# A change to a kernel

A Trainium2 kernel in raw Bass. Each change is traced through the code before it is run; then its result is given, and at the end why.

## The inputs

From the reference program:

~~~python
kernel_name = 'mk_hybrid_d2_jaxref_r8_49b8dd'
~~~

The reference program's inputs, by name, type and shape:

~~~text
L0_attn_a_x: float32 [4, 256, 256]
L0_attn_a_Wq: float32 [256, 256]
L0_attn_a_Wk: float32 [256, 256]
L0_attn_a_Wv: float32 [256, 256]
L0_attn_a_Wg: float32 [256, 256]
L0_attn_a_Wp: float32 [256, 256]
L0_attn_b_norm_scale: float32 [256]
L0_attn_b_conv_w: float32 [256, 1, 4]
L0_attn_b_conv_b: float32 [256]
L0_attn_b_in_proj_w: float32 [768, 256]
L0_attn_b_dt_bias: float32 [256]
L0_attn_b_head_mix: float32 [16, 16]
L0_attn_b_out_proj_w: float32 [256, 256]
L0_ffn_w_gate: float32 [256, 8]
L0_ffn_w1: float32 [8, 256, 512]
L0_ffn_w3: float32 [8, 256, 512]
L0_ffn_w2: float32 [8, 512, 256]
L1_attn_a_W_qkv: float32 [768, 256]
L1_attn_a_b_qkv: float32 [768]
L1_attn_a_W_out: float32 [256, 256]
L1_attn_a_b_out: float32 [256]
L1_attn_b_Wq: float32 [256, 2048]
L1_attn_b_Wk: float32 [256, 2048]
L1_attn_b_Wv: float32 [256, 2048]
L1_attn_b_Wa: float32 [256, 2048]
L1_attn_b_ba: float32 [2048]
L1_attn_b_Wb: float32 [256, 16]
L1_attn_b_bb: float32 [16]
L1_attn_b_Wg: float32 [256, 2048]
L1_attn_b_Wo: float32 [2048, 256]
L1_attn_b_qconv_w: float32 [2048, 4]
L1_attn_b_qconv_b: float32 [2048]
L1_attn_b_kconv_w: float32 [2048, 4]
L1_attn_b_kconv_b: float32 [2048]
L1_attn_b_vconv_w: float32 [2048, 4]
L1_attn_b_vconv_b: float32 [2048]
L1_attn_b_ln_g: float32 [128]
L1_attn_b_ln_b: float32 [128]
L1_ffn_w_ln1: float32 [256]
L1_ffn_wq: float32 [256, 256]
L1_ffn_bq: float32 [256]
L1_ffn_wk: float32 [256, 256]
L1_ffn_bk: float32 [256]
L1_ffn_wv: float32 [256, 256]
L1_ffn_bv: float32 [256]
L1_ffn_wo: float32 [256, 256]
L1_ffn_w_ln2: float32 [256]
L1_ffn_w_router: float32 [256, 8]
L1_ffn_w_gate_e: float32 [8, 256, 176]
L1_ffn_w_up_e: float32 [8, 256, 176]
L1_ffn_w_down_e: float32 [8, 176, 256]
L1_ffn_w_sh_gate: float32 [256, 704]
L1_ffn_w_sh_up: float32 [256, 704]
L1_ffn_w_sh_down: float32 [704, 256]
L1_ffn_w_sh_eg: float32 [256, 1]
~~~

## The kernel

This version passes the check below. Parts that the changes do not touch are left out, as marked.

~~~python
import numpy as np
import concourse.bass as bass
from concourse import mybir
from contextlib import ExitStack
FP32 = mybir.dt.float32
PART = mybir.dt.float32r
BF16 = mybir.dt.bfloat16
ALU = mybir.AluOpType
ACT = mybir.ActivationFunctionType
AX = mybir.AxisListType
P = 128
B, T, D = 4, 256, 256
# ... lines 13 to 17 left out
E = 8
# ... lines 19 to 22 left out
class Chain:
    def __init__(self, engine, sem):
        self.engine, self.sem, self.count, self.base = engine, sem, 0, 0
    def then(self, instruction):
        self.count += 1
        instruction.then_inc(self.sem, 1)
        self.engine.wait_ge(self.sem, self.base + self.count)
class Core:
    def __init__(self, nc, ctx, args):
        self.nc, self.a = nc, args
        self.stages = 0
        def sb(name, shape, dt=FP32):
            return ctx.enter_context(nc.sbuf_tensor(name, shape, dt))
        self.X = sb("X", [P, NT, D])
        self.XN = sb("XN", [P, NT, D])
        self.XT = sb("XT", [P, KD, N])
        self.ident = sb("ident", [P, P])
        self.PS = ctx.enter_context(nc.psum_tensor("PS", [P, 8, NB], FP32))
# ... lines 41 to 46 left out
        self.sem_ids = [sem.num for sem in self.pool]
# ... lines 48 to 61 left out
        I = EXPERT
# ... lines 63 to 70 left out
class Stage:
    def __init__(self, core, name):
        self.core, self.nc, self.name = core, core.nc, name
# ... lines 74 to 77 left out
    def sb(self, name, shape, dt=FP32):
        return self.ctx.enter_context(self.nc.sbuf_tensor(f"{name}_{self.tag}", shape, dt))
    def sem(self, name):
        s = self.core.pool[len(self.sems)]
        self.sems.append(s)
        return s
# ... lines 84 to 87 left out
def setup(core):
    nc, s = core.nc, Stage(core, "setup")
    x_in, filled = s.sem("x_in"), s.sem("filled")
    with nc.Block() as block:
        @block.sync
        def _(sp):
            sp.dma_start(core.X[:], core.a["L0_attn_a_x"].rearrange("b (i p) d -> p (b i) d", p=P)).then_inc(x_in, 16)
            sp.wait_ge(x_in, 16)
        @block.gpsimd
        def _(pool):
            nc.gpsimd.memset(core.pad[:], 0.0).then_inc(filled, 1)
            nc.gpsimd.memset(core.ident[:], 0.0).then_inc(filled, 1)
# ... lines 100 to 105 left out
def finish(core, out):
    nc, s = core.nc, Stage(core, "finish")
    stored = s.sem("stored")
    with nc.Block() as block:
        @block.sync
        def _(sp):
            sp.dma_start(out.rearrange("b (i p) d -> p (b i) d", p=P), core.X[:]).then_inc(stored, 16)
            sp.wait_ge(stored, 16)
    s.end()
class Norm:
    def __init__(self, core, s, layer=True, rms_eps=None, weight=None, hidden=None, scratch=None):
        self.core, self.layer, self.rms_eps, self.weight = core, layer, rms_eps, weight
# ... lines 118 to 128 left out
        (self.w_in, self.stat_d, self.root_d, self.scale_d, self.tile_v, self.tile_a, self.turned, self.moved_v,
         self.moved_a, self.residual_d, self.chain) = (s.sem("n_" + x) for x in (
# ... lines 131 to 147 left out
        nc, mv, XT, PS = self.core.nc, self.mv, self.core.XT, self.core.PS
# ... lines 149 to 194 left out
        nc, mv, XT, PS = self.core.nc, self.mv, self.core.XT, self.core.PS
# ... lines 196 to 224 left out
        nc, PS = self.core.nc, self.core.PS
# ... lines 226 to 239 left out
    def residual(self, act):
        nc = self.core.nc
        for i in range(NT):
            nc.scalar.activation(self.core.XN[:, i, :], self.src[:, i, :], ACT.Identity, bias=self.shift[:, 0, i:i + 1],
                                 scale=self.scale[:, 0, i:i + 1]).then_inc(self.residual_d, 1)
def linear_attention(core):
    nc, a, X, XT, PS = core.nc, core.a, core.X, core.XT, core.PS
    s = Stage(core, "linattn")
    names = ["Wq", "Wk", "Wg", "Wv", "Wp"]
    W = s.sb("W", [P, 5, KD, D])
    FT = s.sb("FT", [P, 3, KD, N])
    V = s.sb("V", [P, NT, D])
    ST = s.sb("ST", [P, 2, 2, T])
    OT = s.sb("OT", [P, KD, N])
    w_in, mm, ev, v_mm, v_ev, s_mm, s_ev, o_mm, o_ev, y_mm, masked, y_ev = (s.sem(n) for n in (
        "w_in", "mm", "ev", "v_mm", "v_ev", "s_mm", "s_ev", "o_mm", "o_ev", "y_mm", "masked", "y_ev"))
    norm = Norm(core, s, rms_eps=float(np.finfo(np.float32).eps))
    JOBS = [(i, m, n) for i in range(3) for m in range(KD) for n in range(NH)]
    NJ = len(JOBS)
    with nc.Block() as block:
        @block.sync
        def _(sp):
            for i, name in enumerate(names):
                sp.dma_start(W[:, i], a["L0_attn_a_" + name].rearrange("(k p) n -> p k n", p=P)).then_inc(w_in, 16)
# ... lines 264 to 266 left out
        def _(pe):
# ... lines 268 to 270 left out
            for g, (i, m, n) in enumerate(JOBS):
                if g >= 4:
                    pe.wait_ge(ev, g - 3)
                for k in range(KD):
                    last = nc.tensor.matmul(PS[:, g % 4, :], W[:, i, k, m * P:(m + 1) * P],
                                            XT[:, k, n * NB:(n + 1) * NB], start=(k == 0), stop=(k == KD - 1))
                last.then_inc(mm, 1)
            for i in range(NT):
                if i >= 4:
                    pe.wait_ge(v_ev, i - 3)
                for k in range(KD):
                    last = nc.tensor.matmul(PS[:, 4 + i % 4, 0:D], XT[:, k, i * P:(i + 1) * P],
                                            W[:, 3, k, :], start=(k == 0), stop=(k == KD - 1))
# ... lines 284 to 297 left out
            for b in range(B):
# ... lines 299 to 303 left out
                for m in range(KD):
                    nc.tensor.matmul(PS[:, 2 + b % 2, m * T:(m + 1) * T], V[:, 2 * b, m * P:(m + 1) * P],
                                     ST[:, b % 2, 0, :], start=True, stop=False)
                    last = nc.tensor.matmul(PS[:, 2 + b % 2, m * T + P:(m + 1) * T],
                                            V[:, 2 * b + 1, m * P:(m + 1) * P],
                                            ST[:, b % 2, 1, P:T], start=False, stop=True)
                last.then_inc(o_mm, 1)
            for i in range(NT):
# ... lines 312 to 314 left out
                for k in range(KD):
                    last = nc.tensor.matmul(PS[:, 4 + i % 4, 0:D], OT[:, k, i * P:(i + 1) * P],
                                            W[:, 4, k, :], start=(k == 0), stop=(k == KD - 1))
                last.then_inc(y_mm, 1)
        @block.scalar
        def _(act):
# ... lines 321 to 328 left out
            for b in range(B):
# ... lines 330 to 332 left out
                nc.scalar.copy(ST[:, b % 2, 0, :], PS[:, b % 2, 0:T])
                nc.scalar.copy(ST[:, b % 2, 1, P:T], PS[:, b % 2, T + P:2 * T]).then_inc(s_ev, 1)
        @block.gpsimd
        def _(pool):
            for b in range(B):
                pool.wait_ge(s_ev, b + 1)
                for j in range(2):
                    v = ST[:, b % 2, j, j * P:(j + 1) * P]
# ... lines 341 to 344 left out
        def _(dve):
# ... lines 346 to 354 left out
            for i in range(NT):
                dve.wait_ge(y_mm, i + 1)
                nc.vector.tensor_tensor(X[:, i, :], PS[:, 4 + i % 4, 0:D], X[:, i, :],
                                        ALU.add).then_inc(y_ev, 1)
    s.end()
def top2(core, s, dve, c, p, rank):
# ... lines 361 to 367 left out
    for r in range(2):
        c.then(nc.vector.tensor_reduce(m[:], src[:], AX.X, ALU.max))
        c.then(nc.vector.tensor_tensor(eq[:], src[:], bc(m), ALU.is_equal))
        c.then(nc.vector.tensor_tensor(eq[:], eq[:], rank[:].unsqueeze(1).broadcast_to([P, NT, E]), ALU.mult))
        c.then(nc.vector.tensor_reduce(m[:], eq[:], AX.X, ALU.max))
# ... lines 373 to 377 left out
class Routing:
    def __init__(self, core, s, weighted, room=None):
        self.core, self.weighted = core, weighted
        self.TILES = SLOTS // P
# ... lines 382 to 390 left out
        self.before = s.sb("before", [P, P], BF16)
# ... lines 392 to 407 left out
        self.lo = s.sb("lo", [P, 2 * NT])
        self.value = s.sb("value", [P, 2 * NT])
        if room is None:
            room = s.sb("room", [P, 2 * NT * ((3 + weighted) * t + 1)])[:]
# ... lines 412 to 421 stand in the diff
        (self.chain_p, self.consts, self.pick_d, self.sum_mm, self.slot_d, self.owner_d, self.entry_d, self.spread_d,
         self.table_mm, self.token_d) = (s.sem("r_" + x) for x in (
             "chain_p", "consts", "pick_d", "sum_mm", "slot_d", "owner_d", "entry_d", "spread_d", "table_mm", "token_d"))
    def constants(self, pool):
        nc, t = self.core.nc, self.TILES
        c = Chain(pool, self.chain_p)
        nc.gpsimd.memset(self.ones[:], 1.0)
        nc.gpsimd.memset(self.lower[:], float(P))
        c.then(nc.gpsimd.memset(self.before[:], 1.0))
        nc.gpsimd.affine_select(out=self.before[:], in_=self.before[:], compare_op=ALU.is_ge, fill=0.0, base=-1,
# ... lines 432 to 437 stand in the diff
                       allow_small_or_imprecise_dtypes=True)
        nc.gpsimd.iota(self.own[:], [[1, 1]], base=N * self.weighted, channel_multiplier=1,
                       allow_small_or_imprecise_dtypes=True).then_inc(self.consts, 1)
    def ranks(self, pe):
        nc, PS = self.core.nc, self.core.PS
# ... lines 443 to 451 left out
    def table(self, pe, spread):
        nc, PS = self.core.nc, self.core.PS
        w = (1 + self.weighted) * self.TILES
        pe.wait_ge(self.entry_d, 1)
        for j in range(2 * NT):
            pe.wait_ge(self.spread_d, j // NT + 1)
# ... lines 458 to 466 stand in the diff
            nc.vector.memset(self.rank[:, e:e + 1], float(E - e))
            last = nc.vector.memset(self.edges[:, e:e + 1], float(P * e))
        c.then(last)
    def choose(self, dve, c, prob):
        nc = self.core.nc
        c.then(nc.vector.tensor_reduce(self.mx[:], prob[:], AX.X, ALU.add))
# ... lines 473 to 477 left out
        c.then(nc.vector.tensor_reduce(self.weight[:], self.chosen[:], AX.X, ALU.add))
    def place(self, dve, c):
        nc, PS, t = self.core.nc, self.core.PS, self.TILES
# ... lines 481 to 484 left out
        c.then(nc.vector.tensor_reduce(self.count[:], PS[:, 6, 0:NT * E].rearrange("p (i e) -> p e i", e=E), AX.X, ALU.add))
        c.then(nc.vector.tensor_tensor(self.over[:], self.count[:].unsqueeze(2).broadcast_to([P, E, E]),
                                       self.edges[:].unsqueeze(1).broadcast_to([P, E, E]), ALU.is_gt))
        c.then(nc.vector.tensor_reduce(self.used[:], self.over[:], AX.X, ALU.add))
        c.then(nc.vector.tensor_tensor(self.over[:], self.lower[:], self.used[:].unsqueeze(1).broadcast_to([P, E, E]), ALU.mult))
        c.then(nc.vector.tensor_reduce(base[:], self.over[:], AX.X, ALU.add))
# ... lines 491 to 494 left out
        c.then(nc.vector.tensor_reduce(self.where[:].rearrange("p (r i) -> p r i", r=2), self.chosen[:], AX.X, ALU.add))
        c.then(nc.vector.tensor_tensor(self.at_least, by_slot(self.where).broadcast_to([P, 2 * NT, t + 1]),
                                       self.tile_at[:].unsqueeze(1).broadcast_to([P, 2 * NT, t + 1]), ALU.is_ge))
        c.then(nc.vector.tensor_reduce(self.tiles_up[:], self.at_least, AX.X, ALU.add))
        c.then(nc.vector.scalar_tensor_tensor(self.lo[:], self.tiles_up[:], -float(P), self.where[:], ALU.mult, ALU.add))
    def spread(self, dve, spread, half):
        nc = self.core.nc
        h = slice(half * NT, (half + 1) * NT)
        nc.vector.tensor_tensor(spread[:, h], self.lane[:].unsqueeze(1).broadcast_to([P, NT, P]),
# ... lines 504 to 511 left out
        if self.weighted:
            last = nc.vector.tensor_tensor(self.entry[:, :, 1], self.in_tile,
                                           over(self.weight[:].rearrange("p r i -> p (r i)")), ALU.mult)
        last.then_inc(self.entry_d, 1)
    def owners(self, dve, c):
# ... lines 517 to 524 stand in the diff
        if self.weighted:
            nc.vector.tensor_copy(self.share[:], PS[:, 6, P + t:P + 2 * t])
        c.then(nc.vector.tensor_tensor(self.token_f[:], PS[:, 6, P:P + t], self.own[:].broadcast_to([P, t]), ALU.add))
        nc.vector.tensor_copy(self.token[:], self.token_f[:]).then_inc(self.token_d, 1)
def moe(core, a="L0_ffn_"):
    nc, args, X, XN, XT, PS = core.nc, core.a, core.X, core.XN, core.XT, core.PS
    EW = core.EW
    I = EXPERT
    MI = I // P
    TILES = SLOTS // P
# ... lines 535 to 540 left out
    XS = s.sb("XS", [P, TILES, D])
    spread = s.sb("spread", [P, 2 * NT, P])
# ... lines 543 to 547 left out
    g_in, r_mm, tanh_d, sub_d, exp_d, chain_v, base_out, rows_out, x_back = (s.sem(n) for n in (
        "g_in", "r_mm", "tanh_d", "sub_d", "exp_d", "chain_v", "base_out", "rows_out", "x_back"))
# ... lines 550 to 553 left out
    xt_mm, xk_d, gate_mm, up_mm, silu_d, h_d, ht_mm, ht_d, dn_mm, y_ev = (s.sem(n) for n in (
        "xt_mm", "xk_d", "gate_mm", "up_mm", "silu_d", "h_d", "ht_mm", "ht_d", "dn_mm", "y_ev"))
    norm = Norm(core, s)
    routing = Routing(core, s, 1)
    token = routing.token
    rows = core.rows[0:N].rearrange("(i p) d -> p i d", p=P)
    sums = core.sums[0:N].rearrange("(i p) d -> p i d", p=P)
    with nc.Block() as block:
        @block.sync
        def _(sp):
            sp.dma_start(WG[:], args[a + "w_gate"].rearrange("(k p) e -> p k e", p=P)).then_inc(g_in, 16)
            sp.dma_start(sums, X[:]).then_inc(base_out, 16)
            core.load_experts(sp)
            norm.rows_ready(sp)
            sp.dma_start(rows, XN[:]).then_inc(rows_out, 16)
            sp.wait_ge(g_in, 16)
            sp.wait_ge(added, 16 * TILES * (layer_no + 1))
            sp.dma_start(X[:], sums).then_inc(x_back, 16)
            sp.wait_ge(x_back, 16)
        @block.gpsimd
        def _(pool):
# ... lines 575 to 577 left out
            routing.constants(pool)
            pool.wait_ge(core.zeroed, 32)
            pool.wait_ge(rows_out, 16)
            pool.wait_ge(routing.token_d, 1)
# ... lines 582 to 593 left out
        def _(pe):
            norm.tensor(pe)
            norm.ready(pe)
            pe.wait_ge(g_in, 16)
            for i in range(NT):
                for k in range(KD):
                    last = nc.tensor.matmul(PS[:, 7, i * E:(i + 1) * E], XT[:, k, i * P:(i + 1) * P],
# ... lines 601 to 608 stand in the diff
                if t:
                    pe.wait_ge(xk_d, t)
                for k in range(KD):
                    last = nc.tensor.transpose(PS[:, 0, k * P:(k + 1) * P], XS[:, t, k * P:(k + 1) * P], core.ident[:])
# ... lines 613 to 630 left out
            def turn_hidden(t):
# ... lines 632 to 634 left out
                for k in range(MI):
                    last = nc.tensor.transpose(PS[:, 1, k * P:(k + 1) * P], H[:, t % 2, k * P:(k + 1) * P], core.ident[:])
# ... lines 637 to 661 left out
        def _(act):
            norm.scalar(act)
            act.wait_ge(r_mm, 1)
            nc.scalar.activation(logit[:], PS[:, 7, 0:NT * E].rearrange("p (i e) -> p i e", e=E), ACT.Tanh,
                                 scale=1.0 / SOFTCAP).then_inc(tanh_d, 1)
            act.wait_ge(sub_d, 1)
            nc.scalar.activation(prob[:], logit[:], ACT.Exp, scale=SOFTCAP).then_inc(exp_d, 1)
            def answer(t):
                act.wait_ge(dn_mm, t + 1)
                nc.scalar.activation(XS[:, t], PS[:, 6 + t % 2, 0:D], ACT.Copy,
                                     scale=routing.share[:, t:t + 1]).then_inc(y_ev, 1)
            act.wait_ge(routing.token_d, 1)
# ... lines 674 to 682 left out
        def _(dve):
            norm.vector(dve)
            c = Chain(dve, chain_v)
            routing.tables(dve, c)
            dve.wait_ge(tanh_d, 1)
            c.then(nc.vector.tensor_reduce(mx[:], logit[:], AX.X, ALU.max))
            nc.vector.tensor_tensor(logit[:], logit[:], mx[:].unsqueeze(2).broadcast_to([P, NT, E]),
                                    ALU.subtract).then_inc(sub_d, 1)
            dve.wait_ge(exp_d, 1)
            routing.choose(dve, c, prob)
            routing.place(dve, c)
            routing.spread(dve, spread, 0)
            routing.entries(dve, c)
            routing.spread(dve, spread, 1)
            routing.owners(dve, c)
            routing.tokens(dve, c)
# ... lines 699 to 722 left out
def conv_scan(core):
    nc, a, X, XN, XT, PS = core.nc, core.a, core.X, core.XN, core.XT, core.PS
# ... lines 725 to 731 left out
    flat = lambda t: t[:].rearrange("p k n -> p (k n)")
# ... lines 733 to 754 left out
    w_in, c_in, ready, conv_d, xc_d, mm, dt_ev, rot_v, rot_s, g_ev, sp1, dt_d, clip_d, exp_d, cexp, fin, mix_mm, mix_d, y_mm, y_ev, chain_v, chain_p, swap_d, res_d = (
        s.sem(n) for n in (
            "w_in", "c_in", "ready", "conv_d", "xc_d", "mm", "dt_ev", "rot_v", "rot_s", "g_ev", "sp1", "dt_d", "clip_d",
            "exp_d", "cexp", "fin", "mix_mm", "mix_d", "y_mm", "y_ev", "chain_v", "chain_p", "swap_d", "res_d"))
# ... lines 759 to 763 left out
    TILES = KD * NH
    GBANK = lambda g: 4 + g % 4 if g >= 3 * TILES else g % 4
    CUM = XP[:].rearrange("p k b t -> p (k b t)")[:, 0:KD * N]
    with nc.Block() as block:
# ... lines 768 to 783 left out
        def _(pool):
# ... lines 785 to 799 left out
            nc.gpsimd.tensor_tensor(X[:], X[:], XN[:], ALU.add).then_inc(res_d, 1)
        @block.vector
        def _(dve):
# ... lines 803 to 849 left out
            nc.vector.tensor_tensor(flat(VR), flat(VR), flat(DT), ALU.mult).then_inc(dt_d, 1)
# ... lines 851 to 857 left out
            dve.wait_ge(exp_d, 1)
            c.then(nc.vector.tensor_tensor(flat(VR), flat(VR), flat(DT), ALU.mult))
            c.then(nc.vector.tensor_tensor_scan(CUM, KEEP[:], flat(VR), 0.0, ALU.mult, ALU.add))
            dve.wait_ge(exp_d, 2)
# ... lines 862 to 868 left out
            dve.wait_ge(exp_d, 3)
            c.then(nc.vector.tensor_tensor(chunks(A1), chunks(A1), ck(7).unsqueeze(2).broadcast_to([P, ROWS * C, CH]),
                                           ALU.mult))
            nc.vector.tensor_tensor(flat(VR), flat(VR), flat(A1), ALU.add).then_inc(fin, 1)
# ... lines 873 to 878 left out
            dve.wait_ge(res_d, 1)
# ... lines 880 to 884 left out
        def _(act):
# ... lines 886 to 898 left out
            nc.scalar.activation(flat(A2), flat(A2), ACT.Exp, scale=-1.0).then_inc(sp1, 1)
            act.wait_ge(chain_p, 3)
            act.wait_ge(sp1, 1)
            nc.scalar.activation(flat(A2), flat(A2), ACT.Ln, bias=ONE[:]).then_inc(sp1, 1)
            act.wait_ge(clip_d, 1)
            act.wait_ge(dt_d, 1)
            nc.scalar.activation(flat(DT), flat(A2), ACT.Exp).then_inc(exp_d, 1)
            act.wait_ge(exp_d, 1)
            nc.scalar.activation(flat(A2), flat(A2), ACT.Exp, scale=-1.0).then_inc(exp_d, 1)
# ... lines 908 to 910 left out
            nc.scalar.activation(flat(A1), flat(A1), ACT.Exp, scale=-1.0).then_inc(exp_d, 1)
# ... lines 912 to 952 left out
def softmax_attention(core, q, k, v, bq, bk, bv, wo, bo, rope, swapped, dst, **norm_args):
    nc, XT, PS = core.nc, core.XT, core.PS
# ... lines 955 to 959 left out
    W = s.sb("W", [P, 4, KD, D])
# ... lines 961 to 980 left out
    warm = s.sb("warm", [P, 1])
    q_in, k_in, v_in, b_in, consts, mm, ev, kr_d, half_d, km_d, v_mm, v_ev, chain_v, chain_p, swap_d, bo_d = (
        s.sem(n) for n in (
            "q_in", "k_in", "v_in", "b_in", "consts", "mm", "ev", "kr_d", "half_d", "km_d", "v_mm", "v_ev", "chain_v",
            "chain_p", "swap_d", "bo_d"))
    s_mm, max_d, exp_d, t_mm, ta_d, tv_d, o_mm, oc_d, back_mm, on_d, ot_mm, ot_d, y_mm, y_ev = (
        s.sem(n) for n in (
# ... lines 988 to 1005 left out
    with nc.Block() as block:
        @block.sync
        def _(sp):
            norm.sync(sp)
            row = lambda t: t.rearrange("(o n) -> o n", o=1).broadcast_to([P, D])
            load = lambda i, w, sem: sp.dma_start(W[:, i], w.rearrange("(k p) n -> p k n", p=P)).then_inc(sem, 16)
# ... lines 1012 to 1032 left out
        def _(pool):
# ... lines 1034 to 1037 left out
            nc.gpsimd.tensor_copy(IB[:], core.ident[:]).then_inc(consts, 1)
# ... lines 1039 to 1041 left out
            if rope is not None:
                for i, sem in enumerate((q_in, k_in)):
                    pool.wait_ge(sem, QK_IN if i == 0 else 16)
# ... lines 1045 to 1056 left out
        def _(pe):
# ... lines 1058 to 1088 left out
            def mask(g, r):
                if g:
                    pe.wait_ge(exp_d, ROWS * (g - 1) + r + 1)
# ... lines 1092 to 1103 left out
            def turn(g, r):
                u = ROWS * g + r
                pe.wait_ge(exp_d, u + 1)
# ... lines 1107 to 1183 left out
        def _(act):
# ... lines 1185 to 1187 left out
            nc.scalar.activation(warm[:], core.ident[:, 0:1], ACT.Exp)
# ... lines 1189 to 1203 left out
            def exps(g, r):
# ... lines 1205 to 1211 left out
                last.then_inc(exp_d, 1)
# ... lines 1213 to 1230 left out
        def _(dve):
            norm.vector(dve)
            c = Chain(dve, chain_v)
            c.then(nc.vector.tensor_reduce(HALF[:], core.ident[:].rearrange("p (r e d) -> p e r d", e=2, d=HD), AX.XY,
                                           ALU.add))
            nc.vector.tensor_scalar(HALF[:], HALF[:], float(HD) ** -0.5, None, ALU.mult).then_inc(half_d, 1)
# ... lines 1237 to 1271 left out
            def peak(g, r):
# ... lines 1273 to 1276 left out
                nc.vector.tensor_reduce(NM[:, u % (2 * ROWS), 0:per], PS[:, r, :].rearrange("p (h j) -> p h j", h=per),
                                        AX.X, ALU.max, negate=True).then_inc(max_d, 1)
# ... lines 1279 to 1310 left out
def routed_ffn(core):
    nc, a, X, XN, XT, PS = core.nc, core.a, core.X, core.XN, core.XT, core.PS
    I, SH = 176, 704
    HC = I // 2
    ST = -(-SH // P)
    R = E + 1
    TILES = SLOTS // P
    s = Stage(core, "rffn")
    UP = 2 * KD * P
# ... lines 1320 to 1325 left out
    W = s.sb("W", [P, ST, UP + D])
    EWR = s.sb("EWR", [P, E, EX])
    UW = [s.sb(f"UW{q}", [P, ST, UP], PART) for q in range(2)]
    DW = [s.sb(f"DW{q}", [P, ST, D], PART) for q in range(2)]
# ... lines 1330 to 1338 left out
    XS = s.sb("XS", [P, TILES, D])
    G = s.sb("G", [P, 2, NT, D])
    spread = XS[:, 0:8].rearrange("p t d -> p (t d)").rearrange("p (j n) -> p j n", n=P)
    YT = XT
    rows = nc.dram_tensor(f"rows_{s.tag}", (N, D), FP32, kind="Internal").ap()
# ... lines 1344 to 1351 stand in the diff
    xt_mm, xk_d, gu_mm, sr_d, hr_d, th_mm, ht_d, y_mm, y_ev = (s.sem(n) for n in (
        "xt_mm", "xk_d", "gu_mm", "sr_d", "hr_d", "th_mm", "ht_d", "y_mm", "y_ev"))
    gathered, here = core.gathered, 16 * (core.gather_no + 1)
    returned, back = core.returned, 32 * (core.return_no + 1)
# ... lines 1356 to 1358 left out
    routing = Routing(core, s, 0, G[:, 1].rearrange("p i d -> p (i d)"))
    token = routing.token
    half = lambda n: slice(n * NB, (n + 1) * NB)
    with nc.Block() as block:
        @block.sync
        def _(sp):
            sp.dma_start(W[:, 0:1], a["L1_ffn_shared"][:, 0:1]).then_inc(first_in, 16)
# ... lines 1366 to 1369 left out
            sp.dma_start(W[:, 1:ST], a["L1_ffn_shared"][:, 1:ST]).then_inc(rest_in, 16)
# ... lines 1371 to 1376 left out
            sp.wait_ge(first_in, 16)
# ... lines 1378 to 1381 left out
        def _(pool):
            def up_low(m):
                pool.wait_ge(uh_d, m + 1)
                nc.gpsimd.tensor_tensor(UW[1][:, m], W[:, m, 0:UP], UW[0][:, m], ALU.subtract).then_inc(ul_d, 1)
            def down_low(m):
                pool.wait_ge(dh_d, m + 1)
                nc.gpsimd.tensor_tensor(DW[1][:, m], W[:, m, UP:], DW[0][:, m], ALU.subtract).then_inc(dl_d, 1)
            def hidden_low(x):
                pool.wait_ge(hh_d, x + 1)
                nc.gpsimd.tensor_tensor(HP[1][:, x % 3], HF[:, x % 2], HP[0][:, x % 3], ALU.subtract).then_inc(hl_d, 1)
            def gather(t):
# ... lines 1393 to 1398 stand in the diff
            up_low(2)
            for m in range(ST - 1):
                hidden_low(m)
                if m + 1 < ST:
                    down_low(m + 1)
                if m + 3 < ST:
                    up_low(m + 3)
            pool.wait_ge(rows_out, 16)
# ... lines 1407 to 1416 stand in the diff
                for r in range(2):
                    nc.gpsimd.indirect_dma_start(
                        G[:, r, i], None, answers,
                        bass.IndirectOffsetOnAxis(ap=routing.slot[:, r, i:i + 1], axis=0)).then_inc(returned[i], 16)
        @block.tensor
        def _(pe):
            def up(n, m):
                x = n * ST + m
                if x == 0:
                    pe.wait_ge(xl_d, 1)
                if x == ST:
                    pe.wait_ge(xl_d, 2)
                    pe.wait_ge(hr_d, TILES)
                if x == ST + 1:
                    pe.wait_ge(ht_d, TILES)
                if n == 0:
                    pe.wait_ge(uh_d, m + 1)
# ... lines 1434 to 1436 left out
                for q in range(2):
                    for k in range(KD):
                        for step, (qw, qx) in enumerate(PASSES):
                            last = nc.tensor.matmul(PS[:, 2 + 2 * (m % 2) + q, :],
                                                    UW[qw][:, m, (q * KD + k) * P:(q * KD + k + 1) * P],
# ... lines 1442 to 1444 left out
            def down(n, m):
                x = n * ST + m
# ... lines 1447 to 1449 left out
                if x == ST:
                    pe.wait_ge(y_ev, TILES)
                pe.wait_ge(hh_d, x + 1)
                pe.wait_ge(hl_d, x + 1)
                for q in range(KD):
                    for step, (qw, qx) in enumerate(PASSES):
                        last = nc.tensor.matmul(PS[:, q, :], DW[qw][:, m, q * P:(q + 1) * P], HP[qx][:, x % 3],
                                                start=m == 0 and step == 0, stop=m == ST - 1 and step == 2)
                last.then_inc(dn_mm, 1)
            def shared_rows(n, bank):
                pe.wait_ge(yt_ev, KD * n + KD)
                for i in range(4):
                    for k in range(KD):
                        last = nc.tensor.transpose(PS[:, bank + i // 2, (i % 2) * D + k * P:(i % 2) * D + (k + 1) * P],
                                                   YT[:, k, n * NB + i * P:n * NB + (i + 1) * P], core.ident[:])
                    if i % 2:
                        last.then_inc(row_mm, 1)
            def turn(t):
# ... lines 1468 to 1470 left out
                for k in range(KD):
                    last = nc.tensor.transpose(PS[:, 6 + t % 2, k * P:(k + 1) * P], XS[:, t, k * P:(k + 1) * P], core.ident[:])
# ... lines 1473 to 1482 left out
            def turn_hidden(t):
# ... lines 1484 to 1486 left out
                for k in range(2):
                    last = nc.tensor.transpose(PS[0:HC, 4 + t % 2, k * P:(k + 1) * P], HR[:, t % 2, k * HC:(k + 1) * HC],
                                               core.ident[:])
# ... lines 1490 to 1508 left out
            last.then_inc(r_mm, 1)
# ... lines 1510 to 1512 left out
            pe.wait_ge(log_d, 1)
            routing.ranks(pe)
# ... lines 1515 to 1519 left out
            routing.table(pe, spread)
# ... lines 1521 to 1523 left out
            e = routing.experts(pe)
            pe.wait_ge(h_d, ST)
            pe.wait_ge(experts_in, 16)
            pe.wait_ge(routing.token_d, 1)
# ... lines 1528 to 1546 left out
            for m in range(ST):
                down(1, m)
                if m + 3 < ST:
                    up(1, m + 3)
            pe.wait_ge(h_d, 2 * ST)
            shared_rows(1, 2)
# ... lines 1553 to 1558 stand in the diff
            def silu(x):
                act.wait_ge(up_mm, x + 1)
                if x >= 2:
                    act.wait_ge(h_d, x - 1)
                nc.scalar.activation(SG[:, x % 2], PS[:, 2 + 2 * (x % 2), :], ACT.Silu).then_inc(silu_d, 1)
# ... lines 1564 to 1570 left out
                nc.scalar.copy(XS[:, t], PS[:, t % 2, 0:D]).then_inc(y_ev, 1)
            def turned_out(n):
                act.wait_ge(dn_mm, ST * (n + 1))
                for q in range(KD):
                    nc.scalar.copy(YT[:, q, half(n)], PS[:, q, :]).then_inc(yt_ev, 1)
# ... lines 1576 to 1583 stand in the diff
            up_high(2)
            silu(0)
            high(0)
            act.wait_ge(r_mm, 1)
            l = PS[:, 7, 0:NT * R].rearrange("p (i e) -> p i e", e=R)
            nc.scalar.activation(logit[:], l[:, :, 0:E], ACT.Copy)
            nc.scalar.activation(gate[:], l[:, :, E:R], ACT.Sigmoid).then_inc(log_d, 1)
            act.wait_ge(sub_d, 1)
            nc.scalar.activation(prob[:], logit[:], ACT.Exp).then_inc(exp_d, 1)
            down_high(1)
            up_high(3)
            for m in range(1, ST):
                silu(m)
                if m + 3 < ST:
                    up_high(m + 3)
                if m + 1 < ST:
# ... lines 1600 to 1612 left out
            for x in range(ST, 2 * ST):
# ... lines 1614 to 1618 left out
        def _(dve):
            def product(x):
                dve.wait_ge(silu_d, x + 1)
                if x >= 2:
                    dve.wait_ge(hl_d, x - 1)
                nc.vector.tensor_tensor(HF[:, x % 2], SG[:, x % 2], PS[:, 3 + 2 * (x % 2), :], ALU.mult).then_inc(h_d, 1)
            def low(x):
                dve.wait_ge(hh_d, x + 1)
                nc.vector.tensor_tensor(HP[1][:, x % 3], HF[:, x % 2], HP[0][:, x % 3], ALU.subtract).then_inc(hl_d, 1)
            def columns(t):
                dve.wait_ge(xt_mm, t + 1)
                if t >= 4:
                    dve.wait_ge(gu_mm, t - 3)
                nc.vector.tensor_tensor(XK[:, t % 4], PS[:, 6 + t % 2, 0:D].rearrange("p (k n) -> p k n", k=KD),
# ... lines 1633 to 1638 left out
            def routed(j):
                i, r = j // 2, j % 2
                dve.wait_ge(returned[i], back)
                c.then(nc.vector.scalar_tensor_tensor(X[:, i, :], G[:, r, i], routing.weight[:, r, i:i + 1], X[:, i, :],
                                                      ALU.mult, ALU.add))
            def shared(n, bank):
                for i in range(4):
                    dve.wait_ge(row_mm, 2 * n + i // 2 + 1)
                    c.then(nc.vector.scalar_tensor_tensor(X[:, 4 * n + i, :], PS[:, bank + i // 2, (i % 2) * D:(i % 2 + 1) * D],
                                                          gate[:, 4 * n + i], X[:, 4 * n + i, :], ALU.mult, ALU.add))
            norm.vector(dve)
            c = Chain(dve, chain_v)
            dve.wait_ge(xh_d, 1)
            nc.vector.tensor_tensor(XP[1][:, :, half(0)], XT[:, :, half(0)], XP[0][:, :, half(0)], ALU.subtract).then_inc(xl_d, 1)
            routing.tables(dve, c)
            product(0)
            dve.wait_ge(log_d, 1)
            c.then(nc.vector.tensor_reduce(mx[:], logit[:], AX.X, ALU.max))
            nc.vector.tensor_tensor(logit[:], logit[:], mx[:].unsqueeze(2).broadcast_to([P, NT, E]),
                                    ALU.subtract).then_inc(sub_d, 1)
            dve.wait_ge(exp_d, 1)
            routing.choose(dve, c, prob)
            product(1)
            product(2)
            routing.place(dve, c)
            routing.entries(dve, c)
            product(3)
            routing.spread(dve, spread, 0)
            product(4)
            routing.spread(dve, spread, 1)
# ... lines 1669 to 1674 stand in the diff
            for t in range(3):
                columns(t)
            for t in range(TILES):
                if t >= 1:
                    hidden_columns(t - 1)
                if t + 3 < TILES:
                    columns(t + 3)
                dve.wait_ge(sr_d, t + 1)
                if t >= 2:
# ... lines 1684 to 1699 stand in the diff
def delta_attention(core):
    nc, a, X, XN, XT, PS = core.nc, core.a, core.X, core.XN, core.XT, core.PS
    H, HD, TAPS = 16, 128, 4
    BT, OC, C = 64, 32, 8
    NBLK, NO, NI = T // BT, BT // OC, OC // C
    NC = NO * NI
    BH = H * B
# ... lines 1707 to 1718 left out
    QU = 2 * B * C
    outer = Stage(core, "delta")
    sb = outer.sb
# ... lines 1722 to 1756 left out
    DS = flat3(X[:]).rearrange("p (j n t) -> p n j t", n=BH, j=NI)
    GR = flat3(XN[:]).rearrange("p (o h w) -> p o h w", o=NO, h=H)
    W = flat3(XT[:]).rearrange("p (n t) -> p n t", n=BH)
    room = lambda r: M[:, r].rearrange("p h q b w -> p (h q b w)")
    by_h = lambda t: t.rearrange("p (h b) w -> p h b w", b=B)
    WH = flat3(X[:]).rearrange("p (r i k n) -> p r i k n", r=2, i=4, k=KD)
# ... lines 1763 to 1777 left out
    c_in, z_mm, beta_d, bias_d, spilt, perm_d, row_mm, row_d, turned_d, row_out = (outer.sem(n) for n in (
# ... lines 1779 to 1781 left out
    with nc.Block() as block:
        @block.sync
        def _(sp):
            pre = "L1_attn_b_"
            sp.dma_start(spill, flat3(X[:])).then_inc(spilt, 16)
# ... lines 1787 to 1842 left out
        def _(dve):
# ... lines 1844 to 1851 left out
            nc.vector.tensor_scalar(CEN[:], core.ident[:], -1.0 / HD, None, ALU.add)
# ... lines 1853 to 1857 left out
            nc.vector.tensor_reduce(SAME[:], core.ident[:].rearrange("p (k b s) -> p b k s", b=B, s=C), AX.XY, ALU.add)
            nc.vector.tensor_reduce(SAMEH[:], core.ident[:].rearrange("p (k b s) -> p b k s", b=2 * B, s=HC), AX.XY, ALU.add)
# ... lines 1860 to 1864 left out
    each = {"p_mm": 4 * H, "ev_d": 3 * H, "tap0": 2 * H, "tap_v": H, "tap_c": 6 * H, "conv_d": 3 * H, "act_d": 3 * H, "raw_d": H, "a_d": 1,
# ... lines 1866 to 1869 left out
            "res_mm": NC, "res_d": NC, "nw_mm": NO * HOPS, "nw_d": NO * HOPS, "nat_d": NO,
            "rest_mm": NO * (NI - 1), "up_mm": NO * NR, "sdec_d": NO, "sadd_d": NO * NR, "gate_mm": H, "gate_d": H, "cen_mm": NW,
# ... lines 1872 to 1875 left out
    (p_mm, ev_d, tap0, tap_v, tap_c, conv_d, act_d, raw_d, a_d, k_d, gr_mm, gr_d,
# ... lines 1877 to 1880 left out
     wg_in, wo_in) = (s.sem(x) for x in each)
    chain_v, chain_p = s.sem("chain_v"), s.sem("chain_p")
    wh_in = [s.sem("wh_in0"), s.sem("wh_in1")]
    m_in = [s.sem("m_in0"), s.sem("m_in1")]
    sc_out = [s.sem(f"sc_out{j}") for j in range(NC)]
# ... lines 1886 to 1894 left out
    with nc.Block() as block:
        @block.sync
        def _(sp):
# ... lines 1898 to 1914 left out
            def spread(n, ci):
# ... lines 1916 to 1957 left out
        def _(pool):
# ... lines 1959 to 1968 left out
            def scale_key(n, h):
                pool.wait_ge(act_d, n * 3 * H + 3 * h + 2)
                k = KQ[:, 0, :, B * h:B * (h + 1), :]
                nc.gpsimd.tensor_scalar(k, k, float(HD) ** -0.5, None, ALU.mult).then_inc(k_d, 1)
# ... lines 1973 to 2031 left out
            def prepare(n, ci):
# ... lines 2033 to 2047 left out
                if z["base_d"] + ci > 1:
                    pool.wait_ge(base_d, z["base_d"] + ci - 1)
                    pool.wait_ge(res_d, z["res_d"] + ci - 1)
# ... lines 2051 to 2107 left out
        def _(pe):
# ... lines 2109 to 2182 left out
            def cross_products(n, o, blocks):
                for x in blocks:
                    old, new = BLOCKS[x]
                    cols = slice(new * C, (new + 1) * C)
                    bank, first = (x, 0) if 0 < x < 5 else (6, x // 5 * 4 * QU)
# ... lines 2188 to 2230 left out
            def update(n, o, r):
                z = base_of(n)
                pe.wait_ge(wt_d, z["wt_d"] + NR * o + r + 1)
                if r == 0:
                    pe.wait_ge(res_d, z["res_d"] + NI * (o + 1))
# ... lines 2236 to 2244 left out
            def gate(n, h):
                z = base_of(n)
                pe.wait_ge(wg_in, z["wg_in"] + 16 * (h // 4 + 1))
                if h >= 2:
                    pe.wait_ge(gate_d, z["gate_d"] + h - 1)
# ... lines 2250 to 2272 left out
            def spread(n, g):
# ... lines 2274 to 2289 left out
            def heads_and_norm(n):
                if n:
# ... lines 2292 to 2302 left out
                    pe.wait_ge(gate_d, H * n)
# ... lines 2304 to 2333 left out
            for n in range(NBLK):
# ... lines 2335 to 2350 left out
                for o in range(NO):
                    key_products(n, o)
                    cross_products(n, o, range(1))
                    for jj in range(NI):
# ... lines 2355 to 2357 left out
                        if jj == 0:
                            pe.wait_ge(res_d, z["res_d"] + ci + 1)
# ... lines 2360 to 2362 left out
                        elif jj < NI - 1:
                            pe.wait_ge(res_d, z["res_d"] + ci + 1)
# ... lines 2365 to 2379 left out
                        if gates:
                            pe.wait_ge(gate_d, z["gate_d"] + 4 * jj + 4)
# ... lines 2382 to 2405 left out
        def _(act):
# ... lines 2407 to 2438 left out
            def square(n, g):
# ... lines 2440 to 2443 left out
                nc.scalar.activation(AF[:, g * NB:(g + 1) * NB], PS[:, 6, :], ACT.Square, scale=float(HD) ** -0.5).then_inc(sq_d, 1)
# ... lines 2445 to 2529 left out
            def gate(n, h):
                act.wait_ge(gate_mm, base_of(n)["gate_mm"] + h + 1)
                nc.scalar.activation(GATES[:, h // 2, h % 2], PS[:, 6 + h % 2, 0:B * BT], ACT.Sigmoid).then_inc(gate_d, 1)
# ... lines 2533 to 2602 left out
        def _(dve):
# ... lines 2604 to 2662 left out
            def chunk(n, o, jj):
# ... lines 2664 to 2688 left out
                carry(r, 1).then_inc(res_d, 1)
# ... lines 2690 to 2695 left out
                else:
                    nc.vector.tensor_tensor(W[:, :, jj * C:(jj + 1) * C], FK, DS[:, :, jj, :], ALU.mult).then_inc(w_d, 1)
                dve.wait_ge(res_d, z["res_d"] + ci + 1)
# ... lines 2699 to 2703 left out
                for s in range(HC + 1):
                    if s < HC:
                        if s >= 2:
                            dve.wait_ge(chain_v, added[s - 2])
                        for half in range(2):
                            x = pair(half, s)
                            at = HC * half + s
                            nc.vector.tensor_tensor(part_q(s)[:, :, half].rearrange("p (h b) w -> p h b w", b=B), q[:, :, :, x:x + HC - s],
                                                    by_h(FK[:, :, at:at + 1].broadcast_to([P, BH, HC - s])), ALU.mult).then_inc(chain_v, 1)
                            c.count += 1
                        made = c.count
                    if s:
                        u = s - 1
                        dve.wait_ge(chain_v, ready)
                        last = nc.vector.tensor_tensor(fq[:, :, :, u:], fq[:, :, :, u:], part_q(u), ALU.add)
                        if u < HC - 1:
                            last.then_inc(chain_v, 1)
# ... lines 2721 to 2725 left out
                dve.wait_ge(chain_v, c.count)
# ... lines 2727 to 2736 left out
            def gated(n, g):
# ... lines 2738 to 2743 left out
                if g == 0:
                    dve.wait_ge(gate_d, z["gate_d"] + H)
# ... lines 2746 to 2789 left out
    y_in, x_in, sum_d = (outer.sem(n) for n in ("y_in", "x_in", "sum_d"))
    with nc.Block() as block:
        @block.sync
        def _(sp):
            sp.dma_start(flat3(X[:]), spill).then_inc(x_in, 16)
# ... lines 2795 to 2801 left out
        def _(dve):
            dve.wait_ge(x_in, 16)
            dve.wait_ge(y_in, 16 * NBLK)
            nc.vector.tensor_tensor(X[:], X[:], XN[:], ALU.add).then_inc(sum_d, 1)
# ... lines 2806 to 2809 left out
        core = Core(nc, ctx, args)
# ... lines 2811 to 2844 left out
def kernel(**inputs):
# ... lines 2846 to 2849 left out
    for name, a in inputs.items():
# ... lines 2851 to 2855 left out
        args[name] = nc.dram_tensor(f"in_{name}", a.shape, mybir.dt.from_np(a.dtype), kind="ExternalInput").ap()
# ... lines 2857 to 2875 left out
    for name, a in (("L1_attn_b_heads", heads), ("L1_attn_b_outs", outs), ("L1_ffn_shared", tiles), ("L1_ffn_experts", experts),
# ... lines 2877 to 2879 left out
        args[name] = nc.dram_tensor(f"in_{name}", a.shape, FP32, kind="ExternalInput").ap()
# ... lines 2881 to 2884 left out
~~~

## The check

Each version is built for the chip and then run in the instruction-level simulator with its race detector on. The run must end, and the outputs must be finite and agree with the reference within bounds. A version can fail by a data race, a semaphore race, a deadlock, NaN or inf, wrong values, a read of memory that it has not written, or a refusal by the build. The simulator fills memory that was never written with NaN and refuses most reads of bytes that still belong to an earlier tile. The race detector takes semaphore waits and drains, with what follows from them, as order. Queue order serves between TensorE's matmuls and transposes, except in the row-tile case below; on another engine it does not order a compute instruction's write after an earlier compute instruction's read, whatever the distance. It also counts as data races, when nothing orders them, two engines on one PSUM bank and 32-partition quadrant, reads included; two matmuls from different row tiles of one tiling mode into one bank and quadrant; and two Pool instructions in which different Q7 cores both read or both write the same 16 partitions, the cores being counted from each operand's start partition. A wait on an engine's compute instruction covers its earlier compute instructions. Most reads of SBUF or PSUM bytes last written under another tensor's name are refused, padding included.

## Change 1, to the kernel above

~~~diff
--- before.py
+++ after.py
@@ -412,10 +412,12 @@
         by = lambda at, n: room[:, 2 * NT * at:2 * NT * (at + n)].rearrange("p (j n) -> p j n", n=n)
         self.at_least, self.in_tile = by(0, t + 1), by(t + 1, t)
         self.entry = by(2 * t + 1, (1 + weighted) * t).rearrange("p j (x t) -> p j x t", t=t)
-        self.sought = s.sb("sought", [P, t])
+        self.sought = s.sb("sought", [P, 3, 8])
+        self.digit = s.sb("digit", [P, 3, 8])
+        self.packed = s.sb("packed", [P, 3])
         self.weight = s.sb("weight", [P, 2, NT])
         self.past = s.sb("past", [P, t, E - 1])
-        self.owner = s.sb("owner", [P, t], mybir.dt.int32)
+        self.owner = s.sb("owner", [P, 3], mybir.dt.int32)
         self.token_f = s.sb("token_f", [P, t])
         self.token = s.sb("token", [P, t], mybir.dt.uint32)
         self.share = s.sb("share", [P, t]) if weighted else None
@@ -432,6 +434,9 @@
                                 pattern=[[1, P]], channel_multiplier=-1).then_inc(self.consts, 1)
         nc.gpsimd.affine_select(out=self.lower[:], in_=self.lower[:], compare_op=ALU.is_ge, fill=0.0, base=-1,
                                 pattern=[[1, E], [-1, E]], channel_multiplier=0).then_inc(self.consts, 1)
+        for i in range(8):
+            nc.gpsimd.memset(self.digit[:, :, i], float(E ** i))
+        nc.gpsimd.memset(self.sought[:], 0.0)
         nc.gpsimd.iota(self.lane[:], [[1, P]], base=-P, channel_multiplier=0, allow_small_or_imprecise_dtypes=True)
         nc.gpsimd.iota(self.tile_at[:], [[P, t + 1]], base=0, channel_multiplier=0, allow_small_or_imprecise_dtypes=True)
         nc.gpsimd.iota(self.row[:], [[P, NT]], base=-P - N * self.weighted, channel_multiplier=1,
@@ -458,9 +463,14 @@
             last = nc.tensor.matmul(PS[:, 6, P:P + w], spread[:, j], self.entry[:, j].rearrange("p x t -> p (x t)"),
                                     start=j == 0, stop=j == 2 * NT - 1)
         last.then_inc(self.table_mm, 1)
+    def warm(self, bank, times):
+        nc = self.core.nc
+        for i in range(times):
+            nc.tensor.transpose(self.core.PS[:, bank, 0:P], self.core.ident[:], self.core.ident[:])
     def experts(self, pe):
         pe.wait_ge(self.owner_d, 1)
-        return [pe.value_load(self.owner[0:1, t:t + 1], min_val=0, max_val=E - 1) for t in range(self.TILES)]
+        words = [pe.value_load(self.owner[0:1, w:w + 1], min_val=0, max_val=E ** 8 - 1) for w in range(3)]
+        return [pe.snap((words[t // 8] >> (3 * (t % 8))) & (E - 1)) for t in range(self.TILES)]
     def tables(self, dve, c):
         nc = self.core.nc
         for e in range(E):
@@ -517,8 +527,11 @@
         nc, t = self.core.nc, self.TILES
         c.then(nc.vector.tensor_tensor(self.past[:], self.tile_at[:, 0:t].unsqueeze(2).broadcast_to([P, t, E - 1]),
                                        self.base[:, 1:E].unsqueeze(1).broadcast_to([P, t, E - 1]), ALU.is_ge))
-        c.then(nc.vector.tensor_reduce(self.sought[:], self.past[:], AX.X, ALU.add))
-        nc.vector.tensor_copy(self.owner[:], self.sought[:]).then_inc(self.owner_d, 1)
+        flat = self.sought[:].rearrange("p w i -> p (w i)")
+        c.then(nc.vector.tensor_reduce(flat[:, 0:t], self.past[:], AX.X, ALU.add))
+        c.then(nc.vector.tensor_tensor(self.sought[:], self.sought[:], self.digit[:], ALU.mult))
+        c.then(nc.vector.tensor_reduce(self.packed[:], self.sought[:], AX.X, ALU.add))
+        nc.vector.tensor_copy(self.owner[:], self.packed[:]).then_inc(self.owner_d, 1)
     def tokens(self, dve, c):
         nc, PS, t = self.core.nc, self.core.PS, self.TILES
         dve.wait_ge(self.table_mm, 1)
@@ -601,8 +614,10 @@
                                             WG[:, k, :], start=(k == 0), stop=(k == KD - 1))
             last.then_inc(r_mm, 1)
             routing.ranks(pe)
+            routing.warm(4, 20)
+            routing.table(pe, spread)
             e = routing.experts(pe)
-            routing.table(pe, spread)
+            routing.warm(4, 24)
             pe.wait_ge(core.expert_in, 48 * E)
             def turn(t):
                 pe.wait_ge(x_in[t], x_here)
@@ -1344,8 +1359,7 @@
     answers = nc.dram_tensor(f"answers_{s.tag}", (SLOTS, D), FP32, kind="Internal").ap()
     g_in, first_in, rest_in, experts_in, rows_out, y_out = (s.sem(n) for n in (
         "g_in", "first_in", "rest_in", "experts_in", "rows_out", "y_out"))
-    r_mm, gate_d, log_d, sub_d, exp_d, chain_v, res_d = (s.sem(n) for n in (
-        "r_mm", "gate_d", "log_d", "sub_d", "exp_d", "chain_v", "res_d"))
+    r_mm, log_d, sub_d, exp_d, chain_v = (s.sem(n) for n in ("r_mm", "log_d", "sub_d", "exp_d", "chain_v"))
     xh_d, xl_d, uh_d, ul_d, dh_d, dl_d, hh_d, hl_d = (s.sem(n) for n in (
         "xh_d", "xl_d", "uh_d", "ul_d", "dh_d", "dl_d", "hh_d", "hl_d"))
     up_mm, silu_d, h_d, dn_mm, yt_ev, row_mm = (s.sem(n) for n in ("up_mm", "silu_d", "h_d", "dn_mm", "yt_ev", "row_mm"))
@@ -1393,6 +1407,8 @@
                 nc.gpsimd.indirect_dma_start(XS[:, t], None, rows,
                                              bass.IndirectOffsetOnAxis(ap=token[:, t:t + 1], axis=0)).then_inc(gathered[t], 16)
             routing.constants(pool)
+            pool.wait_ge(first_in, 16)
+            nc.gpsimd.tensor_copy(UW[0][:, 0], W[:, 0, 0:UP]).then_inc(uh_d, 1)
             up_low(0)
             up_low(1)
             down_low(0)
@@ -1407,10 +1423,8 @@
             pool.wait_ge(routing.token_d, 1)
             for t in range(3):
                 gather(t)
-            hidden_low(ST - 1)
             for t in range(3, TILES):
                 gather(t)
-            nc.gpsimd.tensor_tensor(X[:], X[:], XN[:], ALU.add).then_inc(res_d, 1)
             pool.wait_ge(routing.slot_d, 1)
             pool.wait_ge(y_out, 16 * TILES)
             for i in range(NT):
@@ -1553,6 +1567,8 @@
         @block.scalar
         def _(act):
             def up_high(m):
+                if m == 1:
+                    act.wait_ge(uh_d, 1)
                 nc.scalar.copy(UW[0][:, m], W[:, m, 0:UP]).then_inc(uh_d, 1)
             def down_high(m):
                 nc.scalar.copy(DW[0][:, m], W[:, m, UP:]).then_inc(dh_d, 1)
@@ -1576,8 +1592,6 @@
             norm.scalar(act)
             norm.ready(act)
             nc.scalar.copy(XP[0][:, :, half(0)], XT[:, :, half(0)]).then_inc(xh_d, 1)
-            act.wait_ge(first_in, 16)
-            up_high(0)
             act.wait_ge(rest_in, 16)
             up_high(1)
             down_high(0)
@@ -1669,6 +1683,7 @@
             nc.vector.tensor_copy(routing.slot[:].rearrange("p r i -> p (r i)"), routing.where[:]).then_inc(routing.slot_d, 1)
             routing.owners(dve, c)
             product(5)
+            low(5)
             routing.tokens(dve, c)
             dve.wait_ge(xh_d, 2)
             nc.vector.tensor_tensor(XP[1][:, :, half(1)], XT[:, :, half(1)], XP[0][:, :, half(1)], ALU.subtract).then_inc(xl_d, 1)
@@ -1684,16 +1699,17 @@
                     dve.wait_ge(th_mm, t - 1)
                 nc.vector.tensor_tensor(HR[:, t % 2], SR[:, t % 2], PS[:, 2 + t % 2, I:2 * I], ALU.mult).then_inc(hr_d, 1)
             hidden_columns(TILES - 1)
-            dve.wait_ge(res_d, 1)
+            c.then(nc.vector.tensor_tensor(X[:], X[:], XN[:], ALU.add))
             j = 0
             for x in range(ST, 2 * ST):
                 product(x)
                 low(x)
                 if x == ST:
                     shared(0, 6)
-                for _ in range(3 if x > ST else 0):
+                for _ in range(2 * (0, 1, 1, 2, 1, 2)[x - ST]):
                     routed(j)
                     j += 1
+            routed(14)
             routed(15)
             shared(1, 2)
     s.end()
~~~

### Trace

1. The diff, hunk by hunk.
   - `Routing` tensors: `sought` becomes [P,3,8]; `digit` [P,3,8] and `packed` [P,3] are new; `owner` becomes int32 [P,3].
   - `constants`: eight memsets of `digit[:, :, i]` and one memset of `sought`, on Pool.
   - `warm`: transposes of `core.ident` into a given bank. `experts`: three loads, then shifts and masks.
   - `owners`: reduce into `flat[:, 0:t]`, multiply by `digit`, sum to `packed`, cast to `owner`, then `owner_d`.
   - `moe` tensor block: warm bank 4 twenty times, table, experts, warm bank 4 twenty-four times.
   - `routed_ffn`: semaphores `gate_d` and `res_d` go.
   - Pool now copies `UW[0][:, 0]` and increments `uh_d`. Act loses `up_high(0)` and its wait on `first_in`, and gains a wait on `uh_d` in `up_high(1)`.
   - Pool loses `hidden_low(ST - 1)` and the add `X + XN`. DVE gains `low(5)` after `product(5)`, and the add.
   - The `routed` schedule changes.

2. Is the packed number exact? Each owner is 0 to 7 and the digits are 8^0 to 8^7, so a word is at most 8^8 − 1 = 16777215. That is below 2^24, so the fp32 sum is exact, and the cast gives the integer. For t = 0 the shift is 0; for t = 9 it takes word 1 with shift 3; for t = 23 it would be word 2 with shift 21. The mask is 7. `max_val=E ** 8 - 1` matches the bound.

3. Are the unused digits of `sought` written? `nc.gpsimd.memset(self.sought[:], 0.0)` comes before the iota of `tile_at` and before the iota of `own`, which carries the last `consts` increment. `place` already reads `tile_at` before `owners`. The `consts` wait itself stands in left-out lines, but a wait that covers `tile_at` covers the earlier memsets on Pool. The reduce then overwrites `flat[:, 0:t]`, and the product and sum are chained by `c.then`.

4. Does the warm-up disturb bank 4 in `moe`? The PE has passed `norm.ready(pe)` and `ranks`, whose result comes after the routing choice. The transposes are full 128-row operations, fp32 to PSUM, on TensorE. Expert matmuls on the same engine come afterwards in TensorE order, which the check accepts. No printed reader of bank 4 is active then. `ident` is written in setup.

5. Can `table` before `experts` deadlock? `table` needs `entry_d` and `spread_d` up to 2. DVE issues spread 0, entries and spread 1 before `owners`, and then `tokens` waits for `table_mm`. The PE finishes the table, then waits for `owner_d`, which DVE raises without needing the PE's later work. No cycle.

6. `uh_d` now has two incrementers. Pool does `tensor_copy(UW[0][:, 0], ...)` and raises it to 1. Act's first increment is in `up_high(1)`, behind `act.wait_ge(uh_d, 1)`. So 1 is Pool's and 2 onwards are Act's. Pool's `up_low(0)` waits for its own copy through `uh_d >= 1`. Both operands are in SBUF, legal for Pool.

7. Does Act read `W[:, 0]` without `first_in`? `down_high(0)` comes after `up_high(1)`, whose wait on `uh_d` follows Pool's instruction behind `pool.wait_ge(first_in, 16)`. The order carries through.

8. `hl_d` now has two incrementers in the first half. SH = 704 gives ST = 6. Pool runs `hidden_low(m)` for m = 0 to 4, intended values 1 to 5. DVE runs `low(5)`, intended value 6. Is Pool's fifth increment ordered before DVE's?
   - `product(5)` waits `silu_d >= 6` and `dve.wait_ge(hl_d, x - 1)`, that is `hl_d >= 4`. This covers `hidden_low(3)` only.
   - `low(5)` waits `hh_d >= 6`. `hidden_low(4)` waits only `hh_d >= 5` and then has its subtract to do.
   - `owners` and the `slot` copy before it wait on nothing from Pool's fifth subtract. `tokens`, which releases Pool's gathers, is issued after `low(5)`.

9. Might `hh_d >= 6` carry the order? It is Act's `high(5)`, whose body is left out. Its slot is `HP[0][:, 2]`, last used by item 2, so reuse needs `down(0, 2)`, which needs `hl_d >= 3`. `silu(5)` waits `up_mm >= 6` and `h_d >= 4`. `up(0, 5)` needs `up_low(5)`, which Pool issues in trip m = 2, before `hidden_low(3)`. None of these needs `hidden_low(4)`. Pool's trip m = 3 does `hidden_low(3)` and `down_low(4)`, and only then comes `hidden_low(4)`. Act can finish `high(5)` while Pool is there.

10. Which wait is confused? `down(0, 4)` has `pe.wait_ge(hl_d, x + 1)` with x = 4, so `hl_d >= 5`. With `hl_d` at 4, either Pool's `hidden_low(4)` or DVE's `low(5)` takes it to 5. If DVE's does, the PE may read `HP[1][:, 1]` before Pool has written it. `product(6)` waits `hl_d >= 5` too, guarding `HF[:, 0]`, which Pool's `hidden_low(4)` reads; the same ambiguity applies.

11. How was this ordered before? Pool did all six first-half increments. DVE's `low(6)` came after `dve.wait_ge(res_d, 1)`, which Pool's add raised behind `hidden_low(5)`. The new `low(5)` stands before `tokens`, so no such link exists for it.

12. Remaining places. The add into X is now on DVE in the chain, before `shared` and `routed`. The counts of `routed` are 0, 2, 2, 4, 2, 4, giving j = 0 to 13, then 14 and 15, so all sixteen run once. `gate_d` has no printed use left; the sigmoid raises `log_d`. Space growth is under a hundred bytes per partition.

13. Weighing. The one open fault is `hl_d`, raised by Pool and by DVE with no order between the fifth and sixth increments, while the PE waits for 5. It is a counting ambiguity on a semaphore first; the possible early read of `HP[1]` follows from it. The left-out body of `high` could only save it by a wait that its buffers do not call for. The forecast is a semaphore race in `routed_ffn`.

Verdict before the run: it fails with a semaphore race (chance of passing: 19 in 100).

### Result

The version failed with a semaphore race.

~~~text
SemaphoreRace: DVE (I-11586) increments semaphore 118:stage_sem18 from 5 to 6 and is not ordered after PE (I-10005)'s wait for it >= 5, which can be met by Pool (I-9642) (incremented it to 5) and also by this update: on hardware the wait may pass after either.
~~~

## Trying a fix

Steps 8 and 10 found this fault. The message's DVE update from 5 to 6 is `low(5)`; Pool's update to 5 is `hidden_low(4)`; PE's wait for 5 is `down(0, 4)`. DVE must observe `hl_d` at 5 before `low(5)` can raise it.

~~~diff
--- before.py
+++ after.py
@@ -1684,4 +1684,5 @@
             routing.owners(dve, c)
             product(5)
+            dve.wait_ge(hl_d, ST - 1)
             low(5)
             routing.tokens(dve, c)
~~~

With ST = 6 the wait asks for Pool's five increments, so the sixth follows every increment that the PE's wait counts; later ones stay on DVE. `hidden_low(4)` needs `product(4)`, already issued, and copies by Act that likely precede `high(5)`, so no cycle is seen. `uh_d` already has such a guard. What remains is a hidden second fault, perhaps in the add moved to DVE or the bank 4 transposes. Chance of passing: 83 in 100.

The patched version passed the check.

The pass confirms that waiting for `hl_d` at 5 orders the increments, and the patch cures the fault; the patched version was not run on a chip. It gives up any overlap of `low(5)` with `hidden_low(4)`, but keeps the move to DVE. "DVE must observe `hl_d` at 5" is too strong: an order after PE's wait would also do. That Act's copies precede `high(5)` was a guess at left-out lines.

## Why change 1 failed

For a wait for at least a count, an increment that it does not count is safe when it is ordered after the wait, or after the increments that the wait counted. `low(5)` had neither order. Before change 1 all six first-half increments were Pool's, in order.

The hazard is real on a chip too (not run). The Trainium skill, on its page "Trainium Architecture — The Big Picture", says that engines run in parallel and meet only through semaphores. If DVE's increment came first, PE could read `HP[1][:, 1]` before Pool had written it.

The trace in hindsight. Steps 8 to 10 decided it: the wait for 4 in `product(5)`, the missing link to Pool's fifth subtract, and PE's wait for 5. One clause of step 10 is false: `product(6)` comes on DVE after the whole loop over the expert tiles, which the PE starts only after `down(0, 5)` with its wait for `hl_d >= 6`, so it does not share the ambiguity, and `HF[:, 0]` is not exposed. The PE's first-half calls of `down` stand in left-out lines.

Step 9 rested on the left-out body of `high` and on its likely buffer waits; the message settles that no wait there carried the order. Step 4 rested on left-out users of bank 4 and on the left-out wait in `ranks`, and step 3 on the left-out wait on `consts`. The pass of the patched version, which keeps those lines, shows that the check objects to none of them. Step 12's remaining places pass there too.

To carry over. When one of several increments of a counting semaphore moves to another engine, check each wait for at least a count: an increment that the wait does not count, the moved one or a later one, is safe when it is ordered after that wait, or after the increments that the wait counted. A wait for one count less, such as the buffer-reuse wait for `x - 1` here, does not by itself give either order, and the last two increments can then change places.
